# A change to a kernel

A Trainium2 kernel in raw Bass. Each change is traced through the code before it is run; then its result is given, and at the end why.

## The inputs

The reference program's inputs, by name, type and shape:

~~~text
L0_attn_x: float32 [32, 256, 128]
L0_attn_conv_w: float32 [4, 1, 128]
L0_attn_conv_b: float32 [128]
L0_attn_Wp: float32 [128, 128]
L0_attn_bp: float32 [128]
L0_attn_Ws: float32 [128, 64]
L0_attn_bs: float32 [64]
L0_attn_A_log: float32 [64]
L0_attn_dt_log: float32 [64]
L0_attn_Wo: float32 [64, 128]
L0_attn_bo: float32 [128]
L0_ffn_Wr: float32 [128, 64]
L0_ffn_br: float32 [64]
L0_ffn_Wup: float32 [64, 128, 32]
L0_ffn_bup: float32 [64, 32]
L0_ffn_Wgate: float32 [64, 128, 32]
L0_ffn_bgate: float32 [64, 32]
L0_ffn_Wdown: float32 [64, 32, 128]
L0_ffn_bdown: float32 [64, 128]
L0_c: float32 [32, 128]
L0_wmod: float32 [128, 768]
~~~

## The kernel

This version passes the check below. Parts that the changes do not touch are left out, as marked.

~~~python
from contextlib import ExitStack
import concourse.bass as bass
from concourse import mybir
F32 = mybir.dt.float32
F16 = mybir.dt.float16
I32 = mybir.dt.int32
ALU = mybir.AluOpType
ACT = mybir.ActivationFunctionType
AX = mybir.AxisListType
P = 128
CONSTS = ["ident", "ones", "same_half", "before", "from_half0", "shift_up", "pair_sum", "rank"]
CLAMP = 30.0
W_SCALE = 32.0
FS_SCALE = 4096.0
class Chain:
    def __init__(self, eng, sem, start=0):
        self.eng, self.sem, self.n = eng, sem, start
    def add(self, ins):
        ins.then_inc(self.sem, 1)
        self.n = self.n + 1
    def then_wait(self, ins):
        self.add(ins)
        self.eng.wait_ge(self.sem, self.n)
def wait_pairs(eng, sem, n):
    if not isinstance(n, int) or n > 0:
        eng.wait_ge(sem, n)
def adaln_kernel(nc, x, Wp, Ws, Wo, Wr, br, Wup, Wgate, Wdown, bdown, c, wmod, params, consts, sel_const, out):
    B, L, D = x.shape
    N = Ws.shape[1]
    E = Wr.shape[1]
    H = Wup.shape[1] // E
    TAPS = params.shape[1] - 6 - 2 * (E * H // P)
    PAIRS = B // 2
    PT = 2 * L
# ... lines 35 to 40 stand in the diff
    NG = HALF // G
    EPS = 1e-5
    PAD = TAPS - 1
    ROW = L + PAD
    with ExitStack() as ctx:
        def sb(name, shape, dt=F32):
            return ctx.enter_context(nc.sbuf_tensor(name, shape, dt))
        def sem(name):
            return ctx.enter_context(nc.semaphore(name))
        bank = [ctx.enter_context(nc.psum_tensor(f"bank{k}", [P, 512], F32)) for k in range(8)]
        xres = sb("xres", [P, PAIRS * PT])
# ... lines 52 to 58 stand in the diff
        down_hi, down_lo = sb("down_hi", [P, CH * P], F16), sb("down_lo", [P, CH * P], F16)
        mod = sb("mod", [P, 6, B])
        ga_bo = sb("ga_bo", [P, B])
        sort_a, sort_b, sort_c = sb("sort_a", [P, HALF]), sb("sort_b", [P, HALF]), sb("sort_c", [P, HALF])
        wtap = sb("wtap", [P, TAPS, 2 * N])
        wp_sb, ws_sb = sb("wp_sb", [P, 2 * N]), sb("ws_sb", [P, N])
# ... lines 65 to 72 left out
        ssm = sb("ssm", [P, 24])
        c_sb, cs_sb, cT = sb("c_sb", [B, D]), sb("cs_sb", [B, D]), sb("cT", [P, B])
        tmp6 = sb("tmp6", [P, 3, 2 * B])
        bias_p = sb("bias_p", [P, 2])
        decay_row = sb("decay_row", [P, L])
        tick = sb("tick", [P, 2])
        stat, mv = sb("stat", [P, 2, TILES, 6]), sb("mv", [P, 2, TILES, 2])
        rstd = sb("rstd", [P, 2, 5, TILES])
        s1_buf = [sort_c[:, 6 * D + k * PT:6 * D + (k + 1) * PT] for k in range(6)]
# ... lines 82 to 100 stand in the diff
            k = CONSTS.index(name)
# ... lines 102 to 109 stand in the diff
        biasp_done, setup_step, prep_done, ssm_step, ssm_done = (
            sem(n) for n in ("biasp_done", "setup_step", "prep_done", "ssm_step", "ssm_done"))
# ... lines 112 to 119 stand in the diff
            sem(n) for n in ("tr3_done", "h2_ready", "split_step", "split_done", "router_done"))
        sm_step, shifted, exp_done, norm_done, sc_ready, tr4_done, s_ready = (
            sem(n) for n in ("sm_step", "shifted", "exp_done", "norm_done", "sc_ready", "tr4_done", "s_ready"))
        sort_step, swap_in, route_step, cnt_ready, cnt_summed = (
# ... lines 124 to 129 stand in the diff
            sem(n) for n in ("up_done", "gate_done", "fsb_done", "silu_done", "gated", "weighted", "hi_ready",
                             "lo_ready", "down_done"))
        out_done, o_ready, tr5_done, fin_ready, stored = (
            sem(n) for n in ("out_done", "o_ready", "tr5_done", "fin_ready", "stored"))
        x_view = x.rearrange("(h j) (s p) d -> j h p s d", h=2, p=P)
        out_view = out.rearrange("(h j) (s p) d -> j h p s d", h=2, p=P)
        def pair_cols(t, i, w=PT):
            return t[:, bass.ds(i * w, w)]
# ... lines 138 to 155 left out
        MERGE = []
        j = HALF // 2
        while j >= G:
            MERGE.append((apart, j))
            j //= 2
# ... lines 161 to 166 stand in the diff
            def load(dst, src):
                sp_eng.dma_start(dst, src).then_inc(params_in, 16)
            load(cst[:], consts)
            load(c_sb[:], c)
            load(sort_c[:, 0:6 * D], wmod)
# ... lines 172 to 189 left out
            for piece in range(2):
                cut = slice(piece * HALF // 2, (piece + 1) * HALF // 2)
# ... lines 192 to 205 left out
        t1_ps, proj_ps, u_ps, o_ps, t2_ps, t3_ps, lg_ps, t4_ps = bank
        @block.gpsimd
        def _(pool):
            zeros = Chain(pool, zeroed)
            for t in (wo_a[N:P, :], wo_b[0:N, :], bd_a[E:P, :], bd_b[0:E, :], hT[:]):
                zeros.then_wait(nc.gpsimd.memset(t, 0.0))
            steps = Chain(pool, wsplit_step)
# ... lines 213 to 215 left out
            for raw_k, (w, hi, lo) in enumerate(raw):
                steps.then_wait(nc.gpsimd.tensor_scalar(w, w, W_SCALE, None, ALU.mult))
                steps.then_wait(nc.gpsimd.tensor_copy(hi[:], w))
                nc.gpsimd.tensor_tensor(lo[:], w, hi[:], ALU.subtract).then_inc(wsplit_done, 1)
                pool.wait_ge(wsplit_done, raw_k + 1)
            with pool.Fori(0, PAIRS) as i:
                pool.wait_ge(h2_ready, i + 1)
                nc.gpsimd.tensor_copy(pair_cols(h2_hi, i), h2[:]).then_inc(split_step, 1)
                pool.wait_ge(split_step, i + 1)
# ... lines 225 to 230 stand in the diff
            setup = Chain(dve, setup_step)
            dve.wait_ge(params_in, N_PARAMS)
            for k in range(TAPS):
                setup.add(V.tensor_scalar(wtap[:, k, :], wp_sb[:], conv_sb[:, k:k + 1], None, ALU.mult))
            setup.add(V.tensor_scalar(ssm[:, 4:6], ssm_in[:, 1:3], CLAMP, None, ALU.min))
            V.tensor_scalar(ssm[:, 6:8], ssm_in[:, 1:3], CLAMP, 0.0, ALU.subtract, ALU.max).then_inc(ssm_step, 1)
            dve.wait_ge(ssm_done, 2)
            dve.wait_ge(ssm_step, 1)
            setup.then_wait(V.tensor_tensor(ssm[:, 12:14], ssm[:, 6:8], ssm[:, 10:12], ALU.add))
            setup.then_wait(V.tensor_tensor(ssm[:, 14:15], ssm[:, 12:13], ssm[:, 13:14], ALU.mult))
            setup.then_wait(V.tensor_scalar(ssm[:, 15:16], ssm[:, 14:15], -1.0, 1.0, ALU.mult, ALU.add))
# ... lines 242 to 266 left out
            def stats(i, which):
                v = pair_cols(xres, i).rearrange("p (t d) -> p t d", d=D)
                steps = Chain(dve, stat_step[which], i * TILES)
# ... lines 270 to 274 left out
                for t in range(TILES):
                    last = V.bn_aggr(mv[:, which, t, :], stat[:, which, t, :])
                last.then_inc(mv_ready[which], 1)
            def stats1(i):
                dve.wait_ge(x_in, 32 * i + 32)
                stats(i, 0)
            def norm(i, which, xn, xn_read):
                v = pair_cols(xres, i).rearrange("p (t d) -> p t d", d=D)
                r, var = rstd[:, which], mv[:, which, :, 1]
                dve.wait_ge(rs_ready[which], i + 1)
                steps = Chain(dve, norm_step[which], i * 4)
                steps.then_wait(V.tensor_tensor(r[:, 2, :], r[:, 1, :], r[:, 1, :], ALU.mult))
                steps.then_wait(V.scalar_tensor_tensor(r[:, 3, :], var, EPS, r[:, 2, :], ALU.add, ALU.mult))
                steps.then_wait(V.tensor_scalar(r[:, 2, :], r[:, 3, :], -0.5, 1.5, ALU.mult, ALU.add))
                steps.then_wait(V.tensor_tensor(r[:, 4, :], r[:, 1, :], r[:, 2, :], ALU.mult))
                wait_pairs(dve, xn_read, i)
                for t in range(TILES):
                    last = V.tensor_scalar(xn[:, t, :], v[:, t, :], mv[:, which, t, 0:1], r[:, 4, t:t + 1],
                                           ALU.subtract, ALU.mult)
                last.then_inc(xn_ready[which], 1)
            def clamp(i):
                dve.wait_ge(proj_done, i + 1)
                V.tensor_scalar(tcl[:], proj_ps[:], bias_p[:, 0:1], CLAMP, ALU.add, ALU.min).then_inc(clamped, 1)
            def scan(i):
# ... lines 299 to 306 stand in the diff
            def residual(i):
                dve.wait_ge(tr2_done, i + 1)
                V.tensor_tensor(pair_cols(xres, i), t2_ps[:], pair_cols(xres, i), ALU.add).then_inc(resid_done, 1)
                dve.wait_ge(resid_done, i + 1)
                stats(i, 1)
            def softmax_shift(i):
                dve.wait_ge(router_done, i + 1)
                steps = Chain(dve, sm_step, i * 4)
                steps.then_wait(V.tensor_tensor(lg[:], lg_ps[:, 0:TILES * E].rearrange("p (t e) -> p t e", e=E),
                                                br_row[:].unsqueeze(1).to_broadcast([P, TILES, E]), ALU.add))
                steps.then_wait(V.tensor_reduce(smx[:, 0, :], lg[:], AX.X, ALU.max))
                V.tensor_tensor(lgm[:], lg[:], smx[:, 0, :].unsqueeze(2).to_broadcast([P, TILES, E]),
                                ALU.subtract).then_inc(shifted, 1)
            def softmax_scale(i):
                dve.wait_ge(exp_done, i + 1)
                steps = Chain(dve, sm_step, i * 4 + 2)
                steps.then_wait(V.tensor_reduce(smx[:, 1, :], exl[:], AX.X, ALU.add))
                steps.then_wait(V.reciprocal(smx[:, 2, :], smx[:, 1, :]))
# ... lines 325 to 342 stand in the diff
            def exchange(pair_of, k, src, dst):
                a, b = pair_of(src, k)
                oa, ob = pair_of(dst, k)
                V.tensor_tensor(oa, a, b, ALU.max).then_inc(sort_step, 1)
                V.tensor_tensor(ob, a, b, ALU.min).then_inc(sort_step, 1)
            for m, (pair_of, k) in enumerate(plan):
# ... lines 349 to 351 left out
                src = bufs[m % 2]
            dve.wait_ge(swap_in, 64)
            V.tensor_tensor(merged_in[0:E, :], src[0:E, :], sort_c[0:E, HALF - 1::-1], ALU.max).then_inc(sort_step, 1)
            V.tensor_tensor(merged_in[E:P, :], src[E:P, :], sort_c[E:P, HALF - 1::-1], ALU.min).then_inc(sort_step, 1)
            n += 2
            dve.wait_ge(sort_step, n)
            src, dst = merged_in, src
            for pair_of, k in MERGE:
                exchange(pair_of, k, src, dst)
                n += 2
                dve.wait_ge(sort_step, n)
                src, dst = dst, src
            blocks = src[:].rearrange("p (q g) -> p q g", g=G)
            work = dst
# ... lines 366 to 390 stand in the diff
            route.then_wait(V.tensor_scalar(equal, gsum[:], theta, None, ALU.is_equal, ALU.add, accum_out=rc[:, 3:4]))
            V.tensor_copy(rc[:, 4:6], rc[:, 2:4]).then_inc(tie_ready, 1)
            dve.wait_ge(tie_done, 1)
            route.then_wait(V.tensor_copy(gw[:, 3, :], bank[1][:, 0:NG]))
            route.then_wait(V.tensor_tensor_scan(gw[:, 4, :], gw[:, 3, :], gw[:, 3, :], 0.0, ALU.bypass, ALU.add)
                            if False else
                            V.tensor_tensor_scan(gw[:, 4, :], const("ones")[:, 0:NG], gw[:, 3, :], 0.0, ALU.mult, ALU.add))
            route.then_wait(V.tensor_tensor(gw[:, 4, :], gw[:, 4, :], gw[:, 3, :], ALU.subtract))
            route.then_wait(V.tensor_tensor(gw[:, 4, :], gw[:, 4, :], bank[2][:, 0:NG], ALU.add))
            route.then_wait(V.tensor_copy(rc[:, 6:8], bank[3][:, 0:2]))
            route.then_wait(V.tensor_tensor(rc[:, 12:13], rc[:, 6:7], rc[:, 7:8], ALU.add))
            route.then_wait(V.tensor_scalar(rc[:, 12:13], rc[:, 12:13], -1.0, float(BUDGET), ALU.mult, ALU.add))
            route.then_wait(V.scalar_tensor_tensor(gw[:, 5, :], gw[:, 4, :], rc[:, 12:13], equal, ALU.is_lt, ALU.mult))
            route.then_wait(V.tensor_tensor(gw[:, 5, :], gw[:, 5, :], above, ALU.add))
            V.tensor_reduce(rc[:, 13:14], gw[:, 5, :], AX.X, ALU.add).then_inc(rsum_ready, 1)
            dve.wait_ge(rsum_done, 1)
            route.then_wait(V.tensor_copy(rc[:, 14:15], bank[4][:, 0:1]))
            route.then_wait(V.tensor_scalar(gw[:, 0, :], const("rank"), rc[:, 14:15], 2.0, ALU.is_ge, ALU.mult))
            route.then_wait(V.tensor_tensor(gw[:, 0, :], gw[:, 0, :], gmin[:], ALU.max))
            V.tensor_reduce(rc[:, 8:9], gw[:, 0, :], AX.X, ALU.min).then_inc(vswap_ready, 1)
# ... lines 411 to 436 stand in the diff
                dst = fs2[:, bass.ds((i % 2) * PT, PT)]
# ... lines 438 to 451 stand in the diff
                    dve.wait_ge(gate_done, g + 1)
# ... lines 453 to 477 stand in the diff
            A = nc.scalar.activation
            s.dma_start(sort_a[:, 0:2048], Wup).then_inc(w_in, 16)
            s.dma_start(sort_a[:, 2048:4096], Wgate).then_inc(w_in, 16)
            s.dma_start(sort_b[:, 0:2048], Wdown).then_inc(w_in, 16)
            s.wait_ge(params_in, N_PARAMS)
            A(cs_sb[:], c_sb[:], ACT.Silu).then_inc(c_silu, 1)
            s.preload_act_table_set("natural_log_exp_and_others")
            s.wait_ge(ssm_step, 1)
            A(ssm[:, 8:10], ssm[:, 4:6], ACT.Exp).then_inc(ssm_done, 1)
# ... lines 487 to 489 left out
            def rstd_guess(i, which):
                s.wait_ge(mv_ready[which], i + 1)
                A(rstd[:, which, 0, :], mv[:, which, :, 1], ACT.Ln, bias=eps_c).then_inc(rs_step[which], 1)
                s.wait_ge(rs_step[which], i + 1)
                A(rstd[:, which, 1, :], rstd[:, which, 0, :], ACT.Exp, scale=-0.5).then_inc(rs_ready[which], 1)
            def modulate(dst, src, i, m_scale, m_shift):
                for h in range(2):
                    b = bass.ds(i + h * PAIRS, 1)
                    last = A(dst[h], src[:, h * L:(h + 1) * L], ACT.Identity, bias=m_shift[:, b], scale=m_scale[:, b])
                return last
            def affine1(i):
# ... lines 501 to 516 stand in the diff
                s.wait_ge(gate_step, 2 * i + 2)
                for h in range(2):
                    cut, rows = slice(h * L, (h + 1) * L), slice(h * N, (h + 1) * N)
                    last = A(qd[rows, :], ln_c[N:P, cut], ACT.Exp, scale=-1.0)
                last.then_inc(gates_ready, 1)
            def gate_attention(i):
                s.wait_ge(wo_done, i + 1)
                wait_pairs(s, tr2_done, i)
                modulate([att[:, h * L:(h + 1) * L] for h in range(2)], o_ps, i, mod[:, 2, :], ga_bo[:]).then_inc(att_ready, 1)
            def affine2(i):
                s.wait_ge(tr3_done, i + 1)
                wait_pairs(s, router_done, i)
                wait_pairs(s, split_done, i)
                modulate([h2[:, h * L:(h + 1) * L] for h in range(2)], t3_ps, i, mod[:, 4, :], mod[:, 3, :]).then_inc(h2_ready, 1)
            def softmax_exp(i):
                s.wait_ge(shifted, i + 1)
                A(exl[:], lgm[:], ACT.Exp).then_inc(exp_done, 1)
# ... lines 534 to 551 stand in the diff
                A(dst[0:E, 0:L], fsn[0:E, :], ACT.Copy, scale=FS_SCALE)
                A(dst[0:E, L:PT], fsn[E:P, :], ACT.Copy, scale=FS_SCALE)
                A(fs_h1[E:P, :], fsn[E:P, :], ACT.Copy, scale=FS_SCALE).then_inc(fs_hi_ready, 1)
# ... lines 555 to 561 stand in the diff
                for h in range(2):
                    last = A(oT[:, h * L:(h + 1) * L], bank[6][:, h * L:(h + 1) * L], ACT.Copy,
                             scale=mod[:, 5, bass.ds(i + h * PAIRS, 1)])
                last.then_inc(o_ready, 1)
            def experts(i, first=False, last=False):
                for k in range(CH):
                    g = i * CH + k
                    s.wait_ge(up_done, g + 1)
                    wait_pairs(s, gated, g - 1)
                    A(sl[:, k % 2, :], bank[k % 2][:], ACT.Silu, bias=bup_c[:, k:k + 1],
                      scale=1.0 / W_SCALE).then_inc(silu_done, 1)
                    if not (first and k == 0):
# ... lines 574 to 580 stand in the diff
            with s.Fori(1, PAIRS - 1) as i:
                experts(i)
            experts(PAIRS - 1, last=True)
            high_part(PAIRS * CH - 1, CH - 1)
            gate_experts(PAIRS - 1)
        @block.tensor
        def _(pe):
            M = nc.tensor.matmul
            T = nc.tensor.transpose
# ... lines 590 to 594 left out
            for m in range(6):
                last = M(bank[1][:, m * B:(m + 1) * B], sort_c[:, m * D:(m + 1) * D], cT[:], start=True, stop=True)
            last.then_inc(mod_done, 1)
            pe.wait_ge(prep_done, 1)
            pe.wait_ge(zeroed, 5)
            def turn1(i):
                pe.wait_ge(xn_ready[0], i + 1)
                wait_pairs(pe, h_ready, i)
                for t in range(TILES):
                    last = T(t1_ps[:, t * P:(t + 1) * P], xn1[:, t, :], ident)
# ... lines 605 to 611 stand in the diff
                             start=(k == 0), stop=(k == TAPS - 1))
                last.then_inc(proj_done, 1)
            def attention_out(i):
                pe.wait_ge(y_ready, i + 1)
                wait_pairs(pe, att_ready, i)
                M(o_ps[:, 0:L], wo_a[:], y[:], start=True, stop=True)
                M(o_ps[:, L:PT], wo_b[:], y[:], start=True, stop=True).then_inc(wo_done, 1)
            def turn2(i):
                pe.wait_ge(att_ready, i + 1)
                wait_pairs(pe, resid_done, i)
                for t in range(TILES):
                    last = T(t2_ps[:, t * P:(t + 1) * P], att[:, t * P:(t + 1) * P], ident)
                last.then_inc(tr2_done, 1)
            def turn3(i):
                pe.wait_ge(xn_ready[1], i + 1)
                wait_pairs(pe, h2_ready, i)
                for t in range(TILES):
                    last = T(t3_ps[:, t * P:(t + 1) * P], xn2[:, t, :], ident)
                last.then_inc(tr3_done, 1)
            def router(i):
                pe.wait_ge(h2_ready, i + 1)
                wait_pairs(pe, shifted, i)
                for h in range(2):
                    for p in range(TILES // 2):
                        t, k = h * (TILES // 2) + p, p * 2 + h
                        last = M(lg_ps[:, k * E:(k + 1) * E], h2[:, t * P:(t + 1) * P], wr_sb[:], start=True, stop=True)
                last.then_inc(router_done, 1)
            def turn4(i):
                pe.wait_ge(sc_ready, i + 1)
                wait_pairs(pe, s_ready, i)
# ... lines 642 to 662 stand in the diff
            M(bank[3][:, 0:1], ones, rc[:, 4:5], start=True, stop=True)
            M(bank[3][:, 1:2], const("from_half0"), rc[:, 5:6], start=True, stop=True).then_inc(tie_done, 1)
            pe.wait_ge(rsum_ready, 1)
            M(bank[4][:, 0:1], const("pair_sum"), rc[:, 13:14], start=True, stop=True).then_inc(rsum_done, 1)
            pe.wait_ge(rsum_ready, 2)
            M(bank[4][:, 2:3], const("pair_sum"), rc[:, 18:19], start=True, stop=True)
            M(bank[4][:, 3:4], const("shift_up"), rc[:, 19:20], start=True, stop=True).then_inc(rsum_done, 1)
            pe.wait_ge(split_done, PAIRS)
            pe.wait_ge(wsplit_done, N_WEIGHTS)
# ... lines 672 to 680 stand in the diff
                    wait_pairs(pe, o_ready, i)
                    M(bank[6][:, 0:L], bd_a[:], fsn[:], start=True, stop=False, skip_group_check=True)
                    M(bank[6][:, L:PT], bd_b[:], fsn[:], start=False, stop=False, skip_group_check=True)
                pe.wait_ge(lo_ready, g + 1)
                M(bank[6][:], chunk_w(down_hi, k), act_hi[:, k % 4, :], start=False, stop=False, skip_group_check=True)
                M(bank[6][:], chunk_w(down_lo, k), act_hi[:, k % 4, :], start=False, stop=False, skip_group_check=True)
                last = M(bank[6][:], chunk_w(down_hi, k), act_lo[:, k % 4, :], start=False, stop=(k == CH - 1),
                         skip_group_check=True)
                last.then_inc(down_done, 1)
                if k == CH - 1:
                    pe.wait_ge(down_done, g + 1)
                    pe.sem_inc(out_done, 1)
# ... lines 693 to 699 stand in the diff
            def experts(i, first=False, last=False):
                hi, lo = pair_cols(h2_hi, i), pair_cols(h2_lo, i)
                fs = fs2[:, bass.ds((i % 2) * PT, PT)]
                for k in range(CH):
                    g = i * CH + k
# ... lines 705 to 707 left out
                    M(bank[k % 2][:], chunk_w(up_lo, k), hi, start=False, stop=True).then_inc(up_done, 1)
# ... lines 709 to 711 left out
                    M(bank[2 + k % 2][:], chunk_w(gate_lo, k), hi, start=False, stop=True).then_inc(gate_done, 1)
# ... lines 713 to 715 left out
                    M(bank[4 + k % 2][:], chunk_w(sel, k), fs, start=True, stop=True).then_inc(fsb_done, 1)
                    if k >= 2:
                        down(i, k - 2)
                    elif not first:
# ... lines 720 to 730 stand in the diff
                experts(i)
            experts(PAIRS - 1, last=True)
            down(PAIRS - 1, CH - 2)
            down(PAIRS - 1, CH - 1)
            turn5(PAIRS - 1)
def shape_constants(np):
    p = np.arange(128)
    half, e = p // 64, p % 64
    src, dst = p[:, None], p[None, :]
    same = half[:, None] == half[None, :]
    blocks = [
        src == dst,
        np.ones((128, 128), bool),
        same,
        same & (src < dst),
        (half[:, None] == 0) & (half[None, :] == 1),
        dst == src + 64,
# ... lines 748 to 757 stand in the diff
def kernel(**inputs):
    import numpy as _np
    import concourse.bacc as _bacc
    from concourse import mybir as _mybir
# ... lines 762 to 766 left out
    E, D, H = ffn["Wup"].shape
    A = 128 // H
# ... lines 769 to 780 left out
    cst, sel = shape_constants(_np)
# ... lines 782 to 789 left out
~~~

## The check

Each version is built for the chip and then run in the instruction-level simulator with its race detector on. The run must end, and the outputs must be finite and agree with the reference within bounds. A version can fail by a data race, a semaphore race, a deadlock, NaN or inf, wrong values, a read of memory that it has not written, or a refusal by the build. The simulator fills memory that was never written with NaN and refuses most reads of bytes that still belong to an earlier tile. The race detector takes semaphore waits and drains, with what follows from them, as order. Queue order serves between TensorE's matmuls and transposes, except in the row-tile case below; on another engine it does not order a compute instruction's write after an earlier compute instruction's read, whatever the distance. It also counts as data races, when nothing orders them, two engines on one PSUM bank and 32-partition quadrant, reads included; two matmuls from different row tiles of one tiling mode into one bank and quadrant; and two Pool instructions in which different Q7 cores both read or both write the same 16 partitions, the cores being counted from each operand's start partition. A wait on an engine's compute instruction covers its earlier compute instructions. Most reads of SBUF or PSUM bytes last written under another tensor's name are refused, padding included.

## Change 1, to the kernel above

~~~diff
--- before.py
+++ after.py
@@ -35,6 +35,7 @@
     TILES = PT // P
     HALF = PAIRS * L
     CH = E * H // P
+    DIGIT, DIGITS = 7, 10
     EC = P // H
     G = 64
     BUDGET = (B * L // G) * 16
@@ -52,7 +53,7 @@
         scores = sb("scores", [P, HALF])
         h2_hi = sb("h2_hi", [P, PAIRS * PT], F16)
         h2_lo = sb("h2_lo", [P, PAIRS * PT], F16)
-        cst = sb("cst", [P, 7 * P + NG + 4])
+        cst = sb("cst", [P, 7 * P + NG + 10])
         sel = sb("sel", [P, CH * P], F16)
         up_hi, up_lo = sb("up_hi", [P, CH * P], F16), sb("up_lo", [P, CH * P], F16)
         gate_hi, gate_lo = sb("gate_hi", [P, CH * P], F16), sb("gate_lo", [P, CH * P], F16)
@@ -82,19 +83,22 @@
         xn1, xn2 = (v.rearrange("p (t d) -> p t d", d=D) for v in s1_buf[0:2])
         hT = sb("hT", [P, 2, ROW])
         tcl, ex1, ln_c = s1_buf[2:5]
-        sp, over, ub, qd = sb("sp", [P, L]), sb("over", [P, L]), sb("ub", [P, L]), sb("qd", [P, L])
+        sp, over, ub, qd = sb("sp", [P, L]), sb("over", [P, 2 * L]), sb("ub", [P, 2 * L]), sb("qd", [P, L])
         cd, spo, bu, state, y = sb("cd", [P, L]), sb("spo", [P, L]), sb("bu", [P, L]), sb("state", [P, L]), sb("y", [P, L])
         att, h2 = s1_buf[5], sb("h2", [P, PT])
         lg, lgm, exl, sc = (sb(n, [P, TILES, E]) for n in ("lg", "lgm", "exl", "sc"))
         smx = sb("smx", [P, 3, TILES])
         gsum, gmin, gw = sb("gsum", [P, NG]), sb("gmin", [P, NG]), sb("gw", [P, 6, NG])
-        bits = sb("bits", [P, 6], I32)
-        rc = sb("rc", [P, 24])
-        sl, g1, act = (sort_a[:, k * 2 * PT:(k + 1) * 2 * PT].rearrange("p (r t) -> p r t", r=2) for k in range(3))
+        bits = sb("bits", [P, 24], I32)
+        ge = sb("ge", [P, 7, NG])
+        rc = sb("rc", [P, 44])
+        sl, g1 = (sort_a[:, k * 2 * PT:(k + 1) * 2 * PT].rearrange("p (r t) -> p r t", r=2) for k in range(2))
+        act = sort_a[:, 4 * PT:8 * PT].rearrange("p (r t) -> p r t", r=4)
         act_hi, act_lo = (sort_b[:, k * 2 * PT:(k + 1) * 2 * PT].bitcast(F16).rearrange("p (r t) -> p r t", r=4)
                           for k in range(2))
         fs2 = sb("fs2", [P, 2 * PT], F16)
-        fsn, den = sb("fsn", [P, L]), sb("den", [P, 2, L])
+        fsn, eq, cum, kept = (sb(n, [P, L]) for n in ("fsn", "eq", "cum", "kept"))
+        den, rden = sb("den", [P, TILES]), sb("rden", [P, 2 * TILES])
         fs_h1 = sb("fs_h1", [P, L], F16)
         oT = sort_b[:, 4 * PT:5 * PT]
         def const(name):
@@ -102,8 +106,8 @@
             return cst[:, k * P:(k + 1) * P] if name != "rank" else cst[:, k * P:k * P + NG]
         eps_c = cst[:, 7 * P + NG:7 * P + NG + 1]
         one_c = cst[:, 7 * P + NG + 1:7 * P + NG + 2]
-        topbit_c = cst[:, 7 * P + NG + 2:7 * P + NG + 3]
-        expscale_c = cst[:, 7 * P + NG + 3:7 * P + NG + 4]
+        expscale_c = cst[:, 7 * P + NG + 2:7 * P + NG + 3]
+        topdigit_c = cst[:, 7 * P + NG + 3:7 * P + NG + 10]
         ident = const("ident")
         params_in, w_in, br_in, x_in, x_half = (sem(n) for n in ("params_in", "w_in", "br_in", "x_in", "x_half"))
         c_silu, cT_done, cT_copied, mod_done = (sem(n) for n in ("c_silu", "cT_done", "cT_copied", "mod_done"))
@@ -112,8 +116,8 @@
         zeroed, wsplit_step, wsplit_done = sem("zeroed"), sem("wsplit_step"), sem("wsplit_done")
         mv_ready, rs_step, rs_ready = ([sem(f"{n}{k}") for k in (1, 2)] for n in ("mv_ready", "rs_step", "rs_ready"))
         stat_step, norm_step, xn_ready = ([sem(f"{n}{k}") for k in (1, 2)] for n in ("stat_step", "norm_step", "xn_ready"))
-        tr1_done, h_ready, proj_done, clamped, gate_step, gates_ready = (
-            sem(n) for n in ("tr1_done", "h_ready", "proj_done", "clamped", "gate_step", "gates_ready"))
+        tr1_done, h_ready, proj_done, clamped, gate_step, gates_ready, psum_taken = (
+            sem(n) for n in ("tr1_done", "h_ready", "proj_done", "clamped", "gate_step", "gates_ready", "psum_taken"))
         scan_step, y_ready, wo_done, att_ready, tr2_done, resid_done = (
             sem(n) for n in ("scan_step", "y_ready", "wo_done", "att_ready", "tr2_done", "resid_done"))
         tr3_done, h2_ready, split_step, split_done, router_done = (
@@ -124,6 +128,7 @@
             sem(n) for n in ("sort_step", "swap_in", "route_step", "cnt_ready", "cnt_summed"))
         tie_ready, tie_done, rsum_ready, rsum_done, vswap_ready, vswap_in, fs_ready = (
             sem(n) for n in ("tie_ready", "tie_done", "rsum_ready", "rsum_done", "vswap_ready", "vswap_in", "fs_ready"))
+        choose_step, rden_ready = sem("choose_step"), sem("rden_ready")
         den_done, den_step, fsn_ready, fs_hi_ready, fs2_ready = (
             sem(n) for n in ("den_done", "den_step", "fsn_ready", "fs_hi_ready", "fs2_ready"))
         up_done, gate_done, fsb_done, silu_done, gated, weighted, hi_ready, lo_ready, down_done = (
@@ -161,6 +166,18 @@
         SORTED = 2 * len(plan)
         sorted_in = bufs[(len(plan) - 1) % 2]
         merged_in = bufs[len(plan) % 2]
+        DEEPEST = 7
+        def run_pairs(eng, stages):
+            def step(t):
+                for stage, lag in stages:
+                    if not isinstance(t, int) or 0 <= t - lag < PAIRS:
+                        stage(t - lag)
+            for t in range(DEEPEST + 1):
+                step(t)
+            with eng.Fori(DEEPEST + 1, PAIRS) as t:
+                step(t)
+            for t in range(PAIRS, PAIRS + DEEPEST):
+                step(t)
         block = ctx.enter_context(nc.Block())
         @block.sync
         def _(sp_eng):
@@ -225,6 +242,17 @@
                 nc.gpsimd.tensor_tensor(pair_cols(h2_lo, i), h2[:], pair_cols(h2_hi, i),
                                         ALU.subtract).then_inc(split_done, 1)
                 pool.wait_ge(split_done, i + 1)
+            def low_part(g, k):
+                pool.wait_ge(hi_ready, g + 1)
+                wait_pairs(pool, down_done, g - 3)
+                nc.gpsimd.tensor_tensor(act_lo[:, k % 4, :], act[:, k % 4, :], act_hi[:, k % 4, :],
+                                        ALU.subtract).then_inc(lo_ready, 1)
+                pool.wait_ge(lo_ready, g + 1)
+            for k in range(4):
+                low_part(k, k)
+            with pool.Fori(1, PAIRS * CH // 4) as j:
+                for k in range(4):
+                    low_part(j * 4 + k, k)
         @block.vector
         def _(dve):
             V = nc.vector
@@ -299,8 +327,8 @@
                 dve.wait_ge(gates_ready, i + 1)
                 steps = Chain(dve, scan_step, i * 4)
                 steps.add(V.tensor_scalar(cd[:], qd[:], -2.0, 1.0, ALU.mult, ALU.add))
-                steps.then_wait(V.tensor_tensor(spo[:], sp[:], over[:], ALU.add))
-                steps.then_wait(V.tensor_tensor(bu[:], spo[:], ub[:], ALU.mult))
+                steps.then_wait(V.tensor_tensor(spo[:], sp[:], pair_cols(over, i % 2, L), ALU.add))
+                steps.then_wait(V.tensor_tensor(bu[:], spo[:], pair_cols(ub, i % 2, L), ALU.mult))
                 steps.then_wait(V.tensor_tensor_scan(state[:], decay_row[:], bu[:], 0.0, ALU.mult, ALU.add))
                 wait_pairs(dve, wo_done, i)
                 V.tensor_tensor(y[:], cd[:], state[:], ALU.mult).then_inc(y_ready, 1)
@@ -325,18 +353,8 @@
                 wait_pairs(dve, tr4_done, i)
                 V.tensor_tensor(sc[:], exl[:], smx[:, 2, :].unsqueeze(2).to_broadcast([P, TILES, E]),
                                 ALU.mult).then_inc(sc_ready, 1)
-            def step(t):
-                for stage, lag in ((stats1, 0), (scan, 1), (softmax_shift, 2),
-                                   (lambda i: norm(i, 0, xn1, tr1_done), 0), (residual, 1), (softmax_scale, 2),
-                                   (clamp, 0), (lambda i: norm(i, 1, xn2, tr3_done), 1)):
-                    if not isinstance(t, int) or 0 <= t - lag < PAIRS:
-                        stage(t - lag)
-            for t in range(4):
-                step(t)
-            with dve.Fori(4, PAIRS) as t:
-                step(t)
-            for t in range(PAIRS, PAIRS + 2):
-                step(t)
+            run_pairs(dve, ((lambda i: norm(i, 0, xn1, tr1_done), 1), (clamp, 2), (scan, 3), (softmax_scale, 7),
+                            (softmax_shift, 6), (lambda i: norm(i, 1, xn2, tr3_done), 5), (residual, 4), (stats1, 0)))
             dve.wait_ge(s_ready, PAIRS)
             dve.wait_ge(wsplit_done, N_WEIGHTS)
             src, n = scores, 0
@@ -366,25 +384,31 @@
             route = Chain(dve, route_step)
             route.add(V.tensor_reduce(gsum[:], blocks, AX.X, ALU.add))
             route.then_wait(V.tensor_reduce(gmin[:], blocks, AX.X, ALU.min))
-            cur, bit, trial, hit, inc = (bits[:, k:k + 1] for k in range(5))
-            cnt = rc[:, 0:1]
+            cur, bit, inc = (bits[:, k:k + 1] for k in range(3))
+            digit_bits, trials = bits[:, 8:8 + DIGIT], bits[:, 16:16 + DIGIT]
             route.then_wait(V.memset(cur, 0))
-            route.then_wait(V.tensor_copy(bit, topbit_c.bitcast(I32)))
+            route.then_wait(V.tensor_copy(digit_bits, topdigit_c.bitcast(I32)))
+            def search(i, n_trials, shift):
+                tr, db = trials[:, 0:n_trials], digit_bits[:, 0:n_trials]
+                route.then_wait(V.tensor_tensor(tr, db, cur.to_broadcast([P, n_trials]), ALU.bitwise_or))
+                route.then_wait(V.tensor_tensor(ge[:, 0:n_trials, :], gsum[:].unsqueeze(1).to_broadcast([P, n_trials, NG]),
+                                                tr.bitcast(F32).unsqueeze(2).to_broadcast([P, n_trials, NG]), ALU.is_ge))
+                V.tensor_reduce(rc[:, 24:24 + n_trials], ge[:, 0:n_trials, :], AX.X, ALU.add).then_inc(cnt_ready, 1)
+                dve.wait_ge(cnt_summed, i + 1)
+                route.add(V.tensor_scalar(rc[:, 32:32 + n_trials], bank[0][:, 0:n_trials], float(BUDGET) - 0.5, None,
+                                          ALU.is_ge, ALU.add, accum_out=rc[:, 40:41]))
+                dve.wait_ge(route_step, route.n)
+                route.then_wait(V.tensor_tensor(inc, rc[:, 40:41], digit_bits[:, 0:1], ALU.mult))
+                route.then_wait(V.tensor_tensor(cur, cur, inc, ALU.bitwise_or))
+                route.then_wait(V.tensor_scalar(digit_bits, digit_bits, shift, None, ALU.logical_shift_right))
             base = route.n
             PER = 6
-            with dve.Fori(0, 31) as i:
+            with dve.Fori(0, DIGITS) as i:
                 route.n = base + i * PER
-                route.then_wait(V.tensor_tensor(trial, cur, bit, ALU.bitwise_or))
-                route.add(V.tensor_scalar(gw[:, 0, :], gsum[:], trial.bitcast(F32), None, ALU.is_ge, ALU.add,
-                                          accum_out=cnt))
-                dve.wait_ge(route_step, route.n)
-                V.tensor_copy(rc[:, 1:2], cnt).then_inc(cnt_ready, 1)
-                dve.wait_ge(cnt_summed, i + 1)
-                route.then_wait(V.tensor_scalar(hit, bank[0][:, 0:1], float(BUDGET) - 0.5, None, ALU.is_ge))
-                route.then_wait(V.tensor_tensor(inc, hit, bit, ALU.mult))
-                route.then_wait(V.tensor_tensor(cur, cur, inc, ALU.bitwise_or))
-                route.then_wait(V.tensor_scalar(bit, bit, 1, None, ALU.logical_shift_right))
-            route.n = base + 31 * PER
+                search(i, DIGIT, 3)
+            route.n = base + DIGITS * PER
+            route.then_wait(V.memset(digit_bits, 1))
+            search(DIGITS, 1, 0)
             theta = cur.bitcast(F32)
             above, equal = gw[:, 1, :], gw[:, 2, :]
             route.then_wait(V.tensor_scalar(above, gsum[:], theta, None, ALU.is_gt, ALU.add, accum_out=rc[:, 2:3]))
@@ -411,26 +435,34 @@
             dve.wait_ge(vswap_in, 32)
             route.then_wait(V.tensor_tensor(rc[:, 10:11], rc[:, 8:9], rc[:, 9:10], ALU.min))
             thr = rc[:, 10:11]
-            eq, cum, kept = sort_a if work is sort_b else sort_b, work, sort_c
-            route.add(V.tensor_scalar(kept[:], scores[:], thr, None, ALU.is_gt, ALU.add, accum_out=rc[:, 16:17]))
-            route.add(V.tensor_scalar(eq[:], scores[:], thr, None, ALU.is_equal, ALU.add, accum_out=rc[:, 17:18]))
+            route.add(V.tensor_scalar(work[:], scores[:], thr, None, ALU.is_gt, ALU.add, accum_out=rc[:, 16:17]))
+            route.add(V.tensor_scalar(src[:], scores[:], thr, None, ALU.is_equal, ALU.add, accum_out=rc[:, 17:18]))
             dve.wait_ge(route_step, route.n)
             V.tensor_copy(rc[:, 18:20], rc[:, 16:18]).then_inc(rsum_ready, 1)
             dve.wait_ge(rsum_done, 2)
             route.then_wait(V.tensor_copy(rc[:, 20:22], bank[4][:, 2:4]))
-            route.then_wait(V.tensor_scalar(rc[:, 22:23], rc[:, 14:15], float(G), rc[:, 20:21], ALU.mult, ALU.subtract))
-            ones_row = const("ones")[:, 0:1].to_broadcast([P, HALF])
-            route.then_wait(V.tensor_tensor_scan(cum[:], ones_row, eq[:], rc[:, 21:22], ALU.mult, ALU.add))
-            route.then_wait(V.scalar_tensor_tensor(cum[:], cum[:], rc[:, 22:23], eq[:], ALU.is_le, ALU.mult))
-            route.then_wait(V.tensor_tensor(cum[:], cum[:], kept[:], ALU.add))
-            V.tensor_tensor(scores[:], cum[:], scores[:], ALU.mult).then_inc(fs_ready, 1)
+            V.tensor_scalar(rc[:, 22:23], rc[:, 14:15], float(G), rc[:, 20:21], ALU.mult,
+                            ALU.subtract).then_inc(fs_ready, 1)
             dve.wait_ge(fs_ready, 1)
-            def normalise(i):
+            ties_seen, ties_wanted = rc[:, 21:22], rc[:, 22:23]
+            def choose(i):
+                s_i = pair_cols(scores, i, L)
+                steps = Chain(dve, choose_step, i * 5)
+                steps.then_wait(V.tensor_scalar(eq[:], s_i, thr, None, ALU.is_equal))
+                steps.then_wait(V.tensor_tensor_scan(cum[:], const("ones")[:, 0:1].to_broadcast([P, L]), eq[:], ties_seen,
+                                                     ALU.mult, ALU.add))
+                steps.add(V.tensor_copy(ties_seen, cum[:, L - 1:L]))
+                steps.then_wait(V.scalar_tensor_tensor(eq[:], cum[:], ties_wanted, eq[:], ALU.is_le, ALU.mult))
+                steps.then_wait(V.scalar_tensor_tensor(kept[:], s_i, thr, eq[:], ALU.is_gt, ALU.add))
+                if not isinstance(i, int) or i > 0:
+                    dve.wait_ge(down_done, (i - 1) * CH + 1)
+                V.tensor_tensor(fsn[:], kept[:], s_i, ALU.mult).then_inc(fsn_ready, 1)
+            def denominator(i):
                 dve.wait_ge(den_done, i + 1)
-                steps = Chain(dve, den_step, i * 2)
-                steps.then_wait(V.tensor_scalar(den[:, 0, :], bank[7][:, 0:L], 1e-6, None, ALU.add))
-                steps.then_wait(V.reciprocal(den[:, 1, :], den[:, 0, :]))
-                V.tensor_tensor(fsn[:], pair_cols(scores, i, L), den[:, 1, :], ALU.mult).then_inc(fsn_ready, 1)
+                r = pair_cols(rden, i % 2, TILES)
+                steps = Chain(dve, den_step, i * 1)
+                steps.then_wait(V.tensor_scalar(den[:], bank[7][:, 0:TILES], 1e-6, None, ALU.add))
+                V.reciprocal(r, den[:]).then_inc(rden_ready, 1)
             def fs_low(i):
                 dve.wait_ge(fs_hi_ready, i + 1)
                 dve.wait_ge(fsn_ready, i + 1)
@@ -438,14 +470,16 @@
                 V.scalar_tensor_tensor(dst[E:P, 0:L], fsn[0:E, :], FS_SCALE, dst[0:E, 0:L], ALU.mult, ALU.subtract)
                 V.scalar_tensor_tensor(dst[E:P, L:PT], fsn[E:P, :], FS_SCALE, fs_h1[E:P, :], ALU.mult,
                                        ALU.subtract).then_inc(fs2_ready, 1)
-            def low_part(g, k):
-                dve.wait_ge(hi_ready, g + 1)
-                wait_pairs(dve, down_done, g - 3)
-                V.tensor_tensor(act_lo[:, k % 4, :], act[:, k % 2, :], act_hi[:, k % 4, :],
-                                ALU.subtract).then_inc(lo_ready, 1)
             def finish(i):
                 dve.wait_ge(tr5_done, i + 1)
-                V.tensor_tensor(pair_cols(xres, i), bank[7][:], pair_cols(xres, i), ALU.add).then_inc(fin_ready, 1)
+                dve.wait_ge(rden_ready, i + 1)
+                v, r = pair_cols(xres, i), pair_cols(rden, i % 2, TILES)
+                for t in range(TILES):
+                    h, p = t // 2, t % 2
+                    cut = slice(t * P, (t + 1) * P)
+                    last = V.scalar_tensor_tensor(v[:, cut], bank[7][:, cut], r[:, 2 * p + h:2 * p + h + 1], v[:, cut],
+                                                  ALU.mult, ALU.add)
+                last.then_inc(fin_ready, 1)
             def experts(i, first=False, last=False):
                 for k in range(CH):
                     g = i * CH + k
@@ -453,25 +487,26 @@
                     dve.wait_ge(silu_done, g + 1)
                     V.scalar_tensor_tensor(g1[:, k % 2, :], bank[2 + k % 2][:], bgate_c[:, k:k + 1], sl[:, k % 2, :],
                                            ALU.add, ALU.mult).then_inc(gated, 1)
-                    if not (first and k == 0):
-                        low_part(g - 1, (k - 1) % CH)
                     dve.wait_ge(gated, g + 1)
                     dve.wait_ge(fsb_done, g + 1)
-                    V.scalar_tensor_tensor(act[:, k % 2, :], bank[4 + k % 2][:], 1.0 / (W_SCALE * FS_SCALE),
+                    wait_pairs(dve, lo_ready, g - 3)
+                    V.scalar_tensor_tensor(act[:, k % 4, :], bank[4 + k % 2][:], 1.0 / (W_SCALE * FS_SCALE),
                                            g1[:, k % 2, :], ALU.mult, ALU.mult).then_inc(weighted, 1)
                     if k == 4 and not first:
                         finish(i - 1)
-                    if k == 7 and not last:
-                        normalise(i + 1)
+                    if k == 6 and not last:
+                        choose(i + 1)
                     if k == 9 and not last:
+                        denominator(i + 1)
+                    if k == 11 and not last:
                         fs_low(i + 1)
-            normalise(0)
+            choose(0)
             fs_low(0)
+            denominator(0)
             experts(0, first=True)
             with dve.Fori(1, PAIRS - 1) as i:
                 experts(i)
             experts(PAIRS - 1, last=True)
-            low_part(PAIRS * CH - 1, CH - 1)
             finish(PAIRS - 1)
         @block.scalar
         def _(s):
@@ -501,16 +536,21 @@
                 s.wait_ge(tr1_done, i + 1)
                 wait_pairs(s, proj_done, i)
                 modulate([hT[:, h, PAD:ROW] for h in range(2)], t1_ps, i, mod[:, 1, :], mod[:, 0, :]).then_inc(h_ready, 1)
+            def take_psum(i):
+                s.wait_ge(proj_done, i + 1)
+                wait_pairs(s, y_ready, i - 1)
+                for h in range(2):
+                    cut, rows = slice(h * L, (h + 1) * L), slice(h * N, (h + 1) * N)
+                    A(pair_cols(over, i % 2, L)[rows, :], proj_ps[0:N, cut], ACT.Relu, bias=bias_p[0:N, 1:2])
+                    last = A(pair_cols(ub, i % 2, L)[rows, :], u_ps[0:N, cut], ACT.Identity, bias=ssm[0:N, 16:17],
+                             scale=ssm[0:N, 13:14])
+                last.then_inc(psum_taken, 1)
             def gates(i):
                 s.wait_ge(clamped, i + 1)
-                wait_pairs(s, y_ready, i)
                 A(ex1[:], tcl[:], ACT.Exp, scale=expscale_c).then_inc(gate_step, 1)
-                for h in range(2):
-                    cut, rows = slice(h * L, (h + 1) * L), slice(h * N, (h + 1) * N)
-                    A(over[rows, :], proj_ps[0:N, cut], ACT.Relu, bias=bias_p[0:N, 1:2])
-                    A(ub[rows, :], u_ps[0:N, cut], ACT.Identity, bias=ssm[0:N, 16:17], scale=ssm[0:N, 13:14])
                 s.wait_ge(gate_step, 2 * i + 1)
                 A(ln_c[N:P, :], ex1[N:P, :], ACT.Ln, bias=one_c[N:P, :]).then_inc(gate_step, 1)
+                wait_pairs(s, y_ready, i)
                 for h in range(2):
                     cut, rows = slice(h * L, (h + 1) * L), slice(h * N, (h + 1) * N)
                     A(sp[rows, :], ex1[0:N, cut], ACT.Ln, bias=one_c[0:N, :])
@@ -534,18 +574,9 @@
             def keep_scores(i):
                 s.wait_ge(tr4_done, i + 1)
                 A(pair_cols(scores, i, L), t4_ps[:, 0:L], ACT.Copy).then_inc(s_ready, 1)
-            def step(t):
-                for stage, lag in ((lambda i: rstd_guess(i, 0), 0), (gate_attention, 1), (softmax_exp, 2),
-                                   (affine1, 0), (lambda i: rstd_guess(i, 1), 1), (keep_scores, 2),
-                                   (gates, 0), (affine2, 1)):
-                    if not isinstance(t, int) or 0 <= t - lag < PAIRS:
-                        stage(t - lag)
-            for t in range(4):
-                step(t)
-            with s.Fori(4, PAIRS) as t:
-                step(t)
-            for t in range(PAIRS, PAIRS + 2):
-                step(t)
+            run_pairs(s, ((take_psum, 2), (affine1, 1), (gates, 2), (gate_attention, 3), (softmax_exp, 6),
+                          (keep_scores, 7), (affine2, 5), (lambda i: rstd_guess(i, 1), 4),
+                          (lambda i: rstd_guess(i, 0), 0)))
             def fs_high(i):
                 s.wait_ge(fsn_ready, i + 1)
                 dst = fs2[:, bass.ds((i % 2) * PT, PT)]
@@ -555,7 +586,7 @@
             def high_part(g, k):
                 s.wait_ge(weighted, g + 1)
                 wait_pairs(s, down_done, g - 3)
-                A(act_hi[:, k % 4, :], act[:, k % 2, :], ACT.Copy).then_inc(hi_ready, 1)
+                A(act_hi[:, k % 4, :], act[:, k % 4, :], ACT.Copy).then_inc(hi_ready, 1)
             def gate_experts(i):
                 s.wait_ge(out_done, i + 1)
                 wait_pairs(s, tr5_done, i)
@@ -574,7 +605,7 @@
                         high_part(g - 1, (k - 1) % CH)
                     if k == 2 and not first:
                         gate_experts(i - 1)
-                    if k == 8 and not last:
+                    if k == 9 and not last:
                         fs_high(i + 1)
             fs_high(0)
             experts(0, first=True)
@@ -605,7 +636,8 @@
                 last.then_inc(tr1_done, 1)
             def project(i):
                 pe.wait_ge(h_ready, i + 1)
-                wait_pairs(pe, gates_ready, i)
+                wait_pairs(pe, psum_taken, i)
+                wait_pairs(pe, clamped, i)
                 M(u_ps[0:N, :].rearrange("p (h t) -> p h t", h=2), ws_sb[:], hT[:, :, PAD:ROW], start=True, stop=True)
                 for k in range(TAPS):
                     last = M(proj_ps[:].rearrange("p (h t) -> p h t", h=2), wtap[:, k, :], hT[:, :, k:k + L],
@@ -642,21 +674,14 @@
                 for p in range(TILES // 2):
                     last = T(t4_ps[:, p * P:(p + 1) * P], sc[:, 2 * p:2 * p + 2, :].rearrange("p t e -> p (t e)"), ident)
                 last.then_inc(tr4_done, 1)
-            def step(t):
-                for stage, lag in ((attention_out, 1), (turn1, 0), (turn2, 1), (turn4, 2), (project, 0), (turn3, 1),
-                                   (router, 1)):
-                    if not isinstance(t, int) or 0 <= t - lag < PAIRS:
-                        stage(t - lag)
-            for t in range(4):
-                step(t)
-            with pe.Fori(4, PAIRS) as t:
-                step(t)
-            for t in range(PAIRS, PAIRS + 2):
-                step(t)
+            run_pairs(pe, ((turn1, 1), (attention_out, 3), (project, 1), (turn2, 3), (turn4, 7), (turn3, 5),
+                           (router, 5)))
             ones = const("ones")
-            with pe.Fori(0, 31) as i:
+            with pe.Fori(0, DIGITS) as i:
                 pe.wait_ge(cnt_ready, i + 1)
-                M(bank[0][:, 0:1], ones, rc[:, 1:2], start=True, stop=True).then_inc(cnt_summed, 1)
+                M(bank[0][:, 0:DIGIT], ones, rc[:, 24:24 + DIGIT], start=True, stop=True).then_inc(cnt_summed, 1)
+            pe.wait_ge(cnt_ready, DIGITS + 1)
+            M(bank[0][:, 0:1], ones, rc[:, 24:25], start=True, stop=True).then_inc(cnt_summed, 1)
             pe.wait_ge(tie_ready, 1)
             M(bank[1][:, 0:NG], const("same_half"), gw[:, 2, :], start=True, stop=True)
             M(bank[2][:, 0:NG], const("before"), gw[:, 2, :], start=True, stop=True)
@@ -672,9 +697,11 @@
             def chunk_w(t, k):
                 return t[:, k * P:(k + 1) * P]
             def denominators(i):
-                if not isinstance(i, int) or i > 0:
-                    pe.wait_ge(fsn_ready, i)
-                M(bank[7][:, 0:L], const("same_half"), pair_cols(scores, i, L), start=True, stop=True).then_inc(den_done, 1)
+                pe.wait_ge(fsn_ready, i + 1)
+                for p in range(TILES // 2):
+                    last = M(bank[7][:, 2 * p:2 * p + 2], fsn[:, p * P:(p + 1) * P], const("same_half")[:, 0:P:E],
+                             start=True, stop=True)
+                last.then_inc(den_done, 1)
             def down(i, k):
                 g = i * CH + k
                 if k == 0:
@@ -693,7 +720,7 @@
             def turn5(i):
                 pe.wait_ge(o_ready, i + 1)
                 if not isinstance(i, int) or i + 1 < PAIRS:
-                    pe.wait_ge(fsn_ready, i + 2)
+                    pe.wait_ge(rden_ready, i + 2)
                 for t in range(TILES):
                     last = T(bank[7][:, t * P:(t + 1) * P], oT[:, t * P:(t + 1) * P], ident)
                 last.then_inc(tr5_done, 1)
@@ -720,11 +747,10 @@
                         down(i - 1, CH - 2 + k)
                     if k == 3 and not first:
                         turn5(i - 1)
-                    if k == 6 and not last:
+                    if k == 9 and not last:
                         if not first:
                             pe.wait_ge(fin_ready, i)
                         denominators(i + 1)
-            pe.wait_ge(fs_ready, 1)
             denominators(0)
             experts(0, first=True)
             with pe.Fori(1, PAIRS - 1) as i:
@@ -748,10 +774,11 @@
         e[:, None] == e[None, :],
         64 * half[:, None] + np.arange(64)[None, :],
     ]
-    tail = np.zeros((128, 4))
-    tail[:, 0], tail[:, 1], tail[:, 2] = 1e-5, 1.0, 2.0
-    tail[:, 3] = 1.0 + half
-    cst = np.concatenate([np.asarray(b, np.float32) for b in blocks] + [tail.astype(np.float32)], axis=1)
+    tail = np.zeros((128, 3), np.float32)
+    tail[:, 0], tail[:, 1] = 1e-5, 1.0
+    tail[:, 2] = 1.0 + half
+    digit = np.broadcast_to((np.arange(1, 8, dtype=np.int32) << 28).view(np.float32), (128, 7))
+    cst = np.concatenate([np.asarray(b, np.float32) for b in blocks] + [tail, digit], axis=1)
     chunk, a = np.arange(16), np.arange(128) // 32
     sel = e[:, None, None] == (4 * chunk[:, None] + a[None, :])[None]
     return cst.astype(np.float32), sel.reshape(128, 16 * 128).astype(np.float16)
~~~

### Trace

1. Hunks in order.
- Constants: DIGIT 7, DIGITS 10; `cst` grows by 6 columns, and its tail is re-indexed.
- `over` and `ub` get two L slots, `bits` 24, `rc` 44, and `ge` is new. `act` has four slots at `sort_a[:, 4*PT:8*PT]`. `eq`, `cum`, `kept`, `den` and `rden` are their own tensors.
- New semaphores: psum_taken, choose_step, rden_ready.
- `run_pairs` with DEEPEST 7 replaces three `step` loops.
- Pool takes over `low_part`. `scan` reads slots i % 2.
- Threshold search goes by 3-bit digits on bank 0. `choose`/`denominator` replace `normalise`; `finish` scales by `rden`.
- ACT: `take_psum` leaves `gates`, and `high_part` uses slot k % 4.
- PE: `project` waits on psum_taken and clamped. Bank 7 denominators, the turn5 wait and the search matmuls change.
- Host: the tail carries digits.

2. Search constants. Columns +3 to +10 hold 1..7 << 28, at most 0x70000000, which is finite and exact in fp32. Ten digits cover bits 30 to 1, then `V.memset(digit_bits, 1)` serves bit 0. Hits times `digit_bits[:, 0:1]` give the digit, since the trials are monotone.

3. Chain count of `search`: or, compare, add of the scalar op, inc, cur, shift make 6, equal to `PER = 6`. cnt_ready and cnt_summed reach 11 on both sides. The next reduce into `rc[:, 24:]` comes after cnt_summed, so the PE read is closed.

4. Do the engines deadlock at step t? DVE norm(t-1), clamp(t-2), scan(t-3), softmax_scale(t-7), softmax_shift(t-6), norm1(t-5) and residual(t-4) need only ACT and PE work of step t-1. ACT affine1(t-1) needs turn1(t-1), which needs DVE norm(t-1). PE project(t-1) needs take_psum(t-2), first on ACT. turn2(t-3) needs gate_attention(t-3), which follows attention_out(t-3). No cycle appears. sm_step also keeps its sequence: shift(0), scale(0), shift(1).

5. Is proj_ps now read by two engines at once? Old `gates` opened with `s.wait_ge(clamped, i + 1)` and read `proj_ps[0:N, cut]` only after it, so ACT followed the DVE clamp. The new code moves that read out:
 `def take_psum(i): s.wait_ge(proj_done, i + 1); wait_pairs(s, y_ready, i - 1)`, then `A(pair_cols(over, ...)[rows, :], proj_ps[0:N, cut], ACT.Relu, ...)`.
 DVE has `dve.wait_ge(proj_done, i + 1)`, then `V.tensor_scalar(tcl[:], proj_ps[:], ...)`.
 Both name bank 1 (`t1_ps, proj_ps, ... = bank`), partitions 0..N-1, so they share quadrants.

6. First trip, i = 0, step t = 2. ACT runs take_psum(0) first: proj_done >= 1, and y_ready at -1 is skipped. DVE runs norm(1), then clamp(0): proj_done >= 1. Does norm(1) order them? It waits rs_ready[0] >= 2, set by rstd_guess(1, 0) at the end of ACT step 1, before take_psum(0). It also waits tr1_done >= 1. Neither covers take_psum(0). In the other direction, take_psum(0) waits on nothing that follows clamp(0). The two reads are unordered.

7. Middle trip, i = 8, t = 10. take_psum(8) waits proj_done 9 and y_ready 7, set by scan(6) in DVE step 9. clamp(8) is in DVE step 10, after norm(9), whose rs_ready 10 comes from ACT step 9. Again no edge. Last trip, i = PAIRS-1: DVE begins with clamp and ACT with take_psum, both released by the same proj_done. The PSUM page of the Trainium skill says that two engines in the same bank and quadrant collide, reads against reads included. psum_taken is waited on by PE only, so it does not separate them.

8. A second question: tcl has one buffer, and `project` no longer waits gates_ready. clamp(i) is held behind gates(i-1) only through norm(i+1), whose rs_ready[0] i+2 comes from the end of ACT step i+1. At i = PAIRS-1 there is no norm(PAIRS). project(PAIRS-1) waits h_ready from affine1(PAIRS-1) and psum_taken from take_psum(PAIRS-2), both ahead of gates(PAIRS-2) on ACT. So the tcl write of clamp(PAIRS-1) is unordered against the Exp read in gates(PAIRS-2). This is another data race, in the tail.

9. `over`/`ub`: take_psum(i) writes slot i % 2 after y_ready i-1, that is scan(i-2), the previous reader of that slot. Closed.

10. Act ring: DVE overwrites slot g % 4 after lo_ready g-3, meaning low_part(g-4) is done, and that waited hi_ready. Pool overwrites act_lo after down_done g-3. Operands are in SBUF only, legal for Pool. Closed.

11. Bank 7: denominators(i+1) waits fin_ready i and fsn_ready i+2. turn5(i-1) waits rden_ready i+1, so the DVE read precedes the transpose write. `fsn` is rewritten after down_done (i-1)*CH+1, past both bias matmuls. The out columns 2p+h match `r[:, 2 * p + h:...]`. Scaling after the transpose is per token, so the division is equivalent.

12. Weighing: the build has no visible objection, and values and waits look consistent. The proj_ps conflict between take_psum and clamp lacks an order on every trip from i = 0 and precedes everything in the expert phase; the tcl race comes only at the tail. The forecast is a data race on PSUM bank 1 between ACT and DVE.

Verdict before the run: it fails with a data race (chance of passing: 4 in 100).

### Result

The version failed with a data race.

~~~text
PsumBankConflict: PSUM bank conflict (core 0): Activation READ(bank1) and the earlier DVE READ(bank1) both use PSUM bank 1, partitions 0-31, and nothing orders them: the earlier instruction is DVE instruction #72 and engine Activation is only synchronized with DVE instructions through #63.
Prior Instruction I-367 : DVE TensorScalarPtr wait:S[proj_done]>=1 out=[dt.float32@sort_c_set+1792:[[4096, 128], [1, 512]]] in=[dt.float32@bank1_set:[[512, 128], [1, 512]], dt.float32@bias_p_set:[[2, 128], [1, 1]], 30] op0=AluOpType.add reverse0=False op1=AluOpType.min reverse1=False apply_transpose=False is_tensor_scalar_addr=False is_scalar_tensor_tensor=False is_tensor_tensor_scan=False negate_second_output=False  update:S[clamped]++1
Current Instruction I-2140 : ACT Activation wait:S[proj_done]>=1 out=[dt.float32@over_set:[[512, 64], [1, 256]]] in=[dt.float32@bank1_set:[[512, 64], [1, 256]], dt.float32@bias_p_set+1:[[2, 64], [1, 1]], 1, 0] func=ActivationFunctionType.Relu 
~~~

## Trying a fix

Steps 5 to 7 found it: DVE instruction #72 is `clamp`, reading bank 1, and I-2140 is the Relu of `take_psum`, synchronized only through #63. ACT must again wait on `clamped`. Step 8's tcl race needs its own wait: `clamp` behind the preceding `gates`.

~~~diff
--- before.py
+++ after.py
@@ -323,4 +323,5 @@
             def clamp(i):
                 dve.wait_ge(proj_done, i + 1)
+                wait_pairs(dve, gates_ready, i)
                 V.tensor_scalar(tcl[:], proj_ps[:], bias_p[:, 0:1], CLAMP, ALU.add, ALU.min).then_inc(clamped, 1)
             def scan(i):
@@ -538,5 +539,5 @@
                 modulate([hT[:, h, PAD:ROW] for h in range(2)], t1_ps, i, mod[:, 1, :], mod[:, 0, :]).then_inc(h_ready, 1)
             def take_psum(i):
-                s.wait_ge(proj_done, i + 1)
+                s.wait_ge(clamped, i + 1)
                 wait_pairs(s, y_ready, i - 1)
                 for h in range(2):
~~~

`clamped` carries `proj_done` with it, so `take_psum` follows both the projection and the DVE read. The added `gates_ready` wait protects tcl and, through `clamped`, the reuse of ex1 and ln_c. The new risk is deadlock: clamp(t-2) needs gates(t-3) from ACT step t-1, and take_psum(t-2) needs a clamp that asks nothing of ACT step t, so no cycle forms. Faults hidden in the search, the expert phase or the left-out lines remain the main doubt. Chance of passing: 77 in 100.

The patched version passed the check.

The run confirms that the patched version ends without a detected race or deadlock and agrees with the reference; it was not run on a chip. The patch cures the fault. It gives up the overlap of the `u_ps` reads with `clamp`. `gates_ready` waits for all of `gates(i-1)` although tcl needs only its Exp, and ACT's own `rs_step` wait already protected ex1. The `gates_ready` hunk was not tested alone. ACT's wait on `clamped` is one way to order the two reads, not the only one: `clamp(i)` could wait for `psum_taken` at `i + 1` instead. ACT issues that `take_psum(i)` after `gates(i-1)`, so by the code this wait would cover tcl too; no run shown tried it.

## Why change 1 failed

The deciding rule is in the message and in the Trainium skill's PSUM page: two engines may not use one bank and quadrant at once, read against read included. Before the change, the `clamped` wait that opened `gates` ordered the two reads, and `wait_pairs(pe, gates_ready, i)` in `project` protected `tcl`. The page reports `PSUM_COLLISION` and mostly wrong data, so reads that overlap on a chip can come back wrong.

The trace in hindsight. The forecast was right. Steps 5 to 7 decided it: both reads start on `proj_done`, and neither `rs_ready` nor `y_ready` joins them. The message confirms trip i = 0; the middle and last trips were not reported but follow from the code. The 6 chain increments, cnt_ready at 11 and y_ready 7 for i = 8 all hold.

Step 8's second fault is real by the code, though no run reported it. The patched version does not have that race: `clamp(i)` now follows the whole of `gates(i-1)`, its Exp included.

The pass supports steps 3, 10 and 11 under the checker, since the patch leaves those parts alone. It also supports step 9, whose `y_ready` wait stays. For step 4 it shows that the graph has no deadlock even with the stronger waits.

Two waits could now go, as they are implied: `clamped` in `gates`, which `take_psum` already waited for, and `clamped` in `project`, which `psum_taken` carries.

To carry over. When a PSUM access, a read included, moves out of a function whose opening wait ordered it after another engine's access to the same bank and quadrant, check that some wait still orders the two. Also check, in the drain steps after the loop as well as inside it, that some wait still protects the buffers that the replaced wait used to protect.
